# A change to a kernel

A Trainium2 kernel in raw Bass for eight cores. Each change is traced through the code before it is run; then its result is given, and at the end why.

## The inputs

From the reference program:

~~~python
kernel_name = 'mk_adj_preln_d4_adj_r2_ec4d1a'
~~~

The reference program's inputs, by name, type and shape, before any split over the cores:

~~~text
x: float32 [8, 1024, 128]
adj: int32 [8, 1024, 1024]
nodemask: float32 [8, 1024]
L0_gnn_weight: float32 [3, 128, 128]
L0_gnn_w_ih: float32 [384, 128]
L0_gnn_w_hh: float32 [384, 128]
L0_gnn_b_ih: float32 [384]
L0_gnn_b_hh: float32 [384]
L1_gnn_Wq: float32 [128, 128]
L1_gnn_Wk: float32 [128, 128]
L1_gnn_Wv: float32 [128, 128]
L1_gnn_Wo: float32 [128, 128]
L1_gnn_bo: float32 [128]
L2_gnn_W: float32 [128, 128]
L2_gnn_a: float32 [256, 1]
L3_gnn_W: float32 [128, 128]
L3_gnn_a: float32 [256, 1]
~~~

## The kernel

This version passes the check below. Parts that the changes do not touch are left out, as marked.

~~~python
from contextlib import ExitStack
from itertools import zip_longest
import concourse.bass as bass
from concourse import mybir
F32, BF16, F16, I32 = mybir.dt.float32, mybir.dt.bfloat16, mybir.dt.float16, mybir.dt.int32
ACT = mybir.ActivationFunctionType
ALU = mybir.AluOpType
P = 128
G, N, D = 8, 1024, 128
T = N // P
HALF = N // 2
TH = T // 2
LAYERS = 3
HEADS, HD = 8, 16
PAIRS = HEADS // 2
SLOT = 32
Q_BLOCKS = (0, 0, 1, 0, 2, 1)
K_BLOCKS = (0, 1, 0, 2, 0, 1)
ROWS = HD * len(Q_BLOCKS)
PARTS = 3
SLOPE = 0.2
EPS = 1e-5
NO_EDGE = -float(2 ** 100)
LOWEST = -3.0e38
LOW_F2 = -float(2 ** 70)
NEWTON = 3
YBUFS, GBUFS = 8, 4
STEPS = 2 * T
RELUS_AHEAD = 4
TOP_AT = 5
NORM_FIRST = 10
WARM_START, WARM_QKV, WARM_SCORES, WARM_NORM, WARM_HALF, WARM_MAXIMA = 21, 14, 8, 20, 10, 9
WEXT = D + 3
PER_BANK = 3
STAGES = 4
H_SCALE = float(2 ** 12)
PROBS = 16
OW = 132
def build(nc, x, adj, adj_t, nodemask, w0_t, wih_t, whh_t, bih, bhh, wq, wk, wv, wo, wo_last, bo,
          gat_w, gat_wt, gat_a, gat_arep, ident, slot_sum, tile_of_row, out):
    with ExitStack() as ctx:
        def sb(name, shape, dt=F32):
            return ctx.enter_context(nc.sbuf_tensor(name, shape, dt))
        def sem(name):
            return ctx.enter_context(nc.semaphore(name))
        w0t_s = sb("w0t_s", [P, LAYERS, D])
        wih_s = sb("wih_s", [P, 3 * D])
        whh_s = sb("whh_s", [P, 3 * D])
        bih_s = sb("bih_s", [P, 3])
        bhh_s = sb("bhh_s", [P, 3])
        brz_s = sb("brz_s", [P, 3])
        nbz_s = sb("nbz_s", [P, 1])
        wq_s = sb("wq_s", [P, D])
        wk_s = sb("wk_s", [P, D])
        wv_s = sb("wv_s", [P, D])
        wo_s = sb("wo_s", [P, D])
        wo_last_s = sb("wo_last_s", [P, 2, D])
        bo_s = sb("bo_s", [P, D])
        gw_s = sb("gw_s", [P, 2, WEXT])
        ga_s = sb("ga_s", [P, 2, 2])
        warep_s = sb("warep_s", [P, 2, 2, P])
        ident_s = sb("ident_s", [P, P])
        identb_s = sb("identb_s", [P, P], BF16)
        slotsum_s = sb("slotsum_s", [P, P])
        row_tile_s = sb("row_tile_s", [PARTS * TH, TH])
        select_s = sb("select_s", [PARTS * TH, TH, P], BF16)
        alone_col = sb("alone_col", [P, T], BF16)
        alone_row = sb("alone_row", [TH, 2, P], BF16)
        top_parts = sb("top_parts", [P, 2, PARTS * TH], BF16)
        top_row = sb("top_row", [PARTS * TH, 2, P], BF16)
        mask_s = sb("mask_s", [P, T])
        edge01 = sb("edge01", [P, T, N], F16)
        noedge = sb("noedge", [P, T, N], BF16)
        noedge_t = sb("noedge_t", [P, T, N], BF16)
        stage = sb("stage", [P, STAGES, N], I32)
        xs = sb("xs", [P, T, D])
        xn = sb("xn", [P, T, D])
        hT = sb("hT", [P, N])
        stats = sb("stats", [P, T, 6])
        mv = sb("mv", [P, T, 2])
        nt1 = sb("nt1", [P, T]); nt2 = sb("nt2", [P, T]); nt3 = sb("nt3", [P, T])
        seed = sb("seed", [P, T], I32)
        h_parts = sb("h_parts", [P, 2, N], F16)
        work = sb("work", [P, PROBS, HALF])
        q_rows = sb("q_rows", [P, HEADS, N], BF16)
        k_rows = sb("k_rows", [P, HEADS, N], BF16)
        qp = sb("qp", [P, PARTS, N], BF16)
        kp = sb("kp", [P, PARTS, N], BF16)
        vp = sb("vp", [P, T, HEADS, SLOT])
        rowmax = sb("rowmax", [P, PAIRS, 2 * T])
        maxrest = sb("maxrest", [P, 2, 2 * T])
        maxpart = sb("maxpart", [P, 2, PARTS * 2 * T], BF16)
        maxrow = sb("maxrow", [PARTS * 2 * T, 2, P], BF16)
        pvs = sb("pvs", [P, 2, HALF])
        rl = sb("rl", [P, HALF])
        rcp = sb("rcp", [P, 4 * TH])
        ctxn = sb("ctxn", [P, PAIRS, HALF])
        junk = sb("junk", [P, 2, N], BF16)
        wh = sb("wh", [P, T, OW])
        fcol = sb("fcol", [P, T, 3])
        mf2 = sb("mf2", [P, T]); gx = sb("gx", [P, T]); gm = sb("gm", [P, T])
        rinv = sb("rinv", [P, T])
        psum = ctx.enter_context(nc.psum_tensor("banks", [P, 8, HALF], F32))
        halves = (slice(0, HALF), slice(HALF, N))
        quarters = (slice(0, HALF // 2), slice(HALF // 2, HALF))
        def two_banks(k):
            return psum[:, k:k + 2, :].rearrange("p a b -> p (a b)")
        workn = work[:, :, :].rearrange("p (a b) n -> p a (b n)", b=2)
        h_hi, h_lo = (h_parts[:, p, :] for p in range(2))
        garep_s = work[:, 0, :].rearrange("p (k c n) -> p k c n", k=2, c=2)
        gwt_s = work[:, 1, 0:2 * D].rearrange("p (k d) -> p k d", k=2)
        wfold_s = q_rows[:, 0:LAYERS, 0:2 * 3 * D].bitcast(F32)
        result = ctxn[:, 0:2, :].rearrange("p a n -> p (a n)")
        aggT, rT, zT, tT, nT, wT, zhT = (workn[:, k, :] for k in range(1, 8))
        hs = workn[:, 5, :]
        ctx_all = xn[:, :, :].rearrange("p t d -> p (t d)")
        f1row = qp[:, 0:2, :].rearrange("p a n -> p (a n)").bitcast(F32)
        gy, gp = work[:, 0:YBUFS, :], work[:, YBUFS:YBUFS + GBUFS, :]
        gup, gexp = work[:, 12:14, :], work[:, 14:16, :]
        bank_a, bank_b = ((0, 1), (2, 3)), ((2, 3), (0, 1))
        wh_banks = tuple((b[0], b[1], a[0]) for a, b in zip(bank_a, bank_b))
        WH_BANKS = len(wh_banks[0])
        f1_bank, f2_bank = (4, 7), (5, 6)
        last_sums, spread = 7, (4, 5, 6, 7)
        def score_bank(u):
            return (4, 7)[u % 2] if u < T else (4, 7, 5, 6)[u % 4]
        def sums(k, half):
            b = (bank_b, bank_a)[half][k][0]
            return psum[:, b:b + 2, 0:2 * OW].rearrange("p b (t c) -> p b t c", c=OW)
        gru_in, late_in = sem("gru_in"), sem("late_in")
        consts_ready, filled_s, folded, wfold_psum, wfold_ready = (
            sem(n) for n in ("consts_ready", "filled", "folded", "wfold_psum", "wfold_ready"))
        CONSTS, FILLS = 4, 5
        edge_ready = sem("edge_ready")
        x_in, stored = sem("x_in"), sem("stored")
        names = ("chain norm_ready turned hT_ready "
                 "hs_ready hnat_ready hi_ready lo_ready agg_ready aggT_ready hn_ready r_ready "
                 "n_ready z_ready rT_ready zT_ready wT_ready t_ready nT_ready h_ready back_ready "
                 "proj_ready part1_ready rest_ready part2_ready part3_ready rows0_in keys0_in rows_in maxpart_ready maxrow_ready rowmax_done "
                 "slot_ready slot_free v_psum v_ready score_ready prob_ready pv_done pair_saved "
                 "wh_psum wh_ready f2_ready f1_psum f1_ready fcol_saved alone_ready alone_psum alone_saved "
                 "small less_one top_ready top_psum toprow_ready gscore_ready relu_ready arg_ready gprob_ready "
                 "gpv_step gout_ready elu_out result_ready mask_in divided ctx_in rcp_ready spread_ready last_divided wo_ready gfold_ready").split()
        S = {n: sem(n) for n in names}
        stage_in = [sem(f"stage_in{k}") for k in range(STAGES)]
        stage_used = [sem(f"stage_used{k}") for k in range(STAGES)]
        max_in = [sem(f"max_in{hp}") for hp in range(PAIRS)]
        def row_uses(hp):
            return [("row", hp, t, a) for t in range(T) for a in range(2)] + [("max", hp)]
        pair_uses = []
        for hp in range(PAIRS):
            uses = row_uses(hp + 1) if hp + 1 < PAIRS else []
            pair_uses.append(uses + ([("sum", hp - 1)] if hp >= 1 else []))
        slot_order = row_uses(0) + sum(pair_uses, []) + [("sum", PAIRS - 1), ("wo",)]
        slot_at = {u: n for n, u in enumerate(slot_order)}
        def slot_bank(n):
            return 2 * (n % 4) if n < 2 * T else 2 * (n % 2)
        block = ctx.enter_context(nc.Block())
        gru_loads = [(ident_s[:], ident), (wih_s[:], wih_t), (w0t_s[:], w0_t.rearrange("l e d -> e l d")), (whh_s[:], whh_t),
                     (bih_s[:], bih), (bhh_s[:], bhh)]
        late_loads = [(wq_s[:], wq), (wk_s[:], wk), (wv_s[:], wv), (gwt_s, gat_wt), (ga_s[:], gat_a), (garep_s, gat_arep),
                      (wo_s[:], wo), (wo_last_s[:], wo_last), (bo_s[:], bo), (gw_s[:, :, 0:D], gat_w), (slotsum_s[:], slot_sum), (row_tile_s[:], tile_of_row)]
        FIRST_PAIR, OTHER_PAIRS = slice(0, 2), slice(2, HEADS)
        def rows_of(eng, heads, keys, parts, landed):
            blocks, src, dst = ((Q_BLOCKS, qp, q_rows), (K_BLOCKS, kp, k_rows))[keys]
            for part in parts:
                eng.wait_ge(S[("part1_ready", "part2_ready", "part3_ready")[part]], 2 * (keys + 1))
                for n, p in enumerate(blocks):
                    if p == part:
                        eng.dma_start(dst[n * HD:(n + 1) * HD, heads, :], src[HD * heads.start:HD * heads.stop, part, :]
                                      ).then_inc(S[landed], 16)
        @block.sync
        def _(sp):
            sp.dma_start(xs[:, :, :], x.rearrange("(t p) d -> p t d", p=P)).then_inc(x_in, 16)
            for n in range(2 * T):
                k, t = n % STAGES, n % T
                if n == STAGES // 2:
                    sp.wait_ge(gru_in, 16 * len(gru_loads))
                if n >= STAGES:
                    sp.wait_ge(stage_used[k], n // STAGES)
                sp.dma_start(stage[:, k, :], (adj, adj_t)[n // T][t * P:(t + 1) * P, :]).then_inc(stage_in[k], 16)
            sp.dma_start(mask_s[:, :], nodemask).then_inc(S["mask_in"], 16)
            rows_of(sp, FIRST_PAIR, 0, range(PARTS), "rows0_in")
            rows_of(sp, FIRST_PAIR, 1, range(1, PARTS), "rows0_in")
            for keys in range(2):
                rows_of(sp, OTHER_PAIRS, keys, range(PARTS), "rows_in")
            def contexts(hp):
                sp.wait_ge(S["divided"], hp + 1)
                for j in range(4):
                    row = (2 * hp + j // 2) * HD
                    sp.dma_start(ctx_all[row:row + HD, halves[j % 2]], ctxn[SLOT * j:SLOT * j + HD, hp, :]).then_inc(S["ctx_in"], 16)
            for hp in range(PAIRS):
                sp.wait_ge(S["maxrow_ready"], hp + 1)
                for p in range(PARTS):
                    sp.dma_start(q_rows[ROWS + p:ROWS + p + 1, 2 * hp:2 * hp + 2, :],
                                 maxrow[p * 2 * T:(p + 1) * 2 * T, hp % 2, :]).then_inc(max_in[hp], 16)
                if hp >= 2:
                    contexts(hp - 2)
            contexts(PAIRS - 2)
            for h in range(2):
                sp.wait_ge(S["result_ready"], h + 1)
                sp.dma_start(out.rearrange("(t p) d -> p t d", p=P)[:, h * TH:(h + 1) * TH, :],
                             result[:, halves[h]].rearrange("p (t d) -> p t d", t=TH)).then_inc(stored, 16)
            sp.wait_ge(stored, 2 * 16)
        @block.gpsimd
        def _(pool):
            filled = 0
            for dst, value in ((junk[:, 0, 0:HALF], 1.0), (vp[:, :, :, :], 0.0), (vp[:, :, :, HD:HD + 1], 1.0),
                               (k_rows[ROWS:ROWS + SLOT, :, :], -1.0), (wh[:, :, D:OW], 1.0)):
                if filled:
                    pool.wait_ge(filled_s, filled)
                pool.memset(dst, value).then_inc(filled_s, 1)
                filled += 1
            for n in range(T, 2 * T):
                k, t = n % STAGES, n % T
                pool.wait_ge(stage_in[k], 16 * (n // STAGES + 1))
                pool.tensor_scalar(noedge_t[:, t, :], stage[:, k, :], 0.0, NO_EDGE, ALU.is_le, ALU.mult
                                   ).then_inc(stage_used[k], 1)
            rows_of(pool, FIRST_PAIR, 1, (0,), "keys0_in")
            for h in range(2):
                pool.wait_ge(S["norm_ready"], 2 * T + (h + 1) * TH)
                x_h = xs[:, h * TH:(h + 1) * TH, :]
                pool.tensor_scalar(x_h, x_h, 1.0, None, ALU.subtract).then_inc(S["less_one"], 1)
        def stage_tiles_done(eng, upto):
            for k in range(STAGES):
                eng.wait_ge(stage_used[k], (upto - k + STAGES - 1) // STAGES)
        @block.vector
        def _(dve):
            v = nc.vector
            links = [0]
            def link(ins):
                links[0] += 1
                ins.then_inc(S["chain"], 1)
                dve.wait_ge(S["chain"], links[0])
            def chain():
                at = [0]
                def mark(ins):
                    links[0] += 1
                    ins.then_inc(S["chain"], 1)
                    at[0] = links[0]
                def before():
                    dve.wait_ge(S["chain"], at[0])
                return mark, before
            def normalise_steps(h, summed=False):
                ts = range(h * TH, (h + 1) * TH)
                c = slice(h * TH, (h + 1) * TH)
                mark, before = chain()
                if not summed:
                    for t in ts:
                        last = v.bn_stats(stats[:, t, :], xs[:, t, :])
                    mark(last)
                    yield
                    before()
                for t in ts:
                    last = v.bn_aggr(mv[:, t, :], stats[:, t, :])
                mark(last)
                yield
                before()
                mark(v.tensor_scalar(nt1[:, c], mv[:, c, 1], EPS, None, ALU.add))
                yield
                before()
                mark(v.tensor_scalar(seed[:, c], nt1[:, c].bitcast(I32), -0.5, float(0x5F3759DF), ALU.mult, ALU.add))
                y, y_next = seed[:, c].bitcast(F32), nt3[:, c]
                for _ in range(NEWTON):
                    yield
                    before()
                    mark(v.tensor_tensor(nt2[:, c], y, y, ALU.mult))
                    yield
                    before()
                    mark(v.scalar_tensor_tensor(out=nt2[:, c], in0=nt2[:, c], scalar=-0.5, in1=nt1[:, c],
                                                op0=ALU.mult, op1=ALU.mult))
                    yield
                    before()
                    mark(v.scalar_tensor_tensor(out=y_next, in0=nt2[:, c], scalar=1.5, in1=y,
                                                op0=ALU.add, op1=ALU.mult))
                    y, y_next = y_next, y
                yield
                before()
                for t in ts:
                    v.tensor_scalar(xn[:, t, :], xs[:, t, :], mv[:, t, 0:1], y[:, t - h * TH:t - h * TH + 1],
                                    ALU.subtract, ALU.mult).then_inc(S["norm_ready"], 1)
            def normalise(*hs, summed=False):
                for _ in zip_longest(*(normalise_steps(h, summed) for h in hs)):
                    pass
            def flat(tiles, h):
                return tiles[:, h * TH:(h + 1) * TH, :].rearrange("p t d -> p (t d)")
            dve.wait_ge(x_in, 16)
            normalise(0, 1)
            for h in range(2):
                dve.wait_ge(S["norm_ready"], TH * (h + 1))
                v.tensor_scalar(hs[:, halves[h]], flat(xn, h), 0.0, H_SCALE, ALU.max, ALU.mult).then_inc(S["hs_ready"], 1)
            dve.wait_ge(gru_in, 16 * len(gru_loads))
            v.tensor_copy(identb_s[:], ident_s[:]).then_inc(consts_ready, 1)
            v.tensor_tensor(brz_s[:], bih_s[:], bhh_s[:], ALU.add).then_inc(consts_ready, 1)
            dve.wait_ge(consts_ready, 2)
            v.tensor_scalar(nbz_s[:], brz_s[:, 1:2], -1.0, None, ALU.mult).then_inc(consts_ready, 1)
            for t in range(T):
                k = t % STAGES
                dve.wait_ge(stage_in[k], 16 * (t // STAGES + 1))
                v.tensor_scalar(edge01[:, t, :], stage[:, k, :], 0.0, None, ALU.not_equal).then_inc(edge_ready, 1)
                v.tensor_scalar(noedge[:, t, :], stage[:, k, :], 0.0, NO_EDGE, ALU.is_le, ALU.mult).then_inc(stage_used[k], 1)
                if t == 0:
                    for h in range(2):
                        dve.wait_ge(S["hi_ready"], h + 1)
                        v.tensor_tensor(h_lo[:, halves[h]], hs[:, halves[h]], h_hi[:, halves[h]], ALU.subtract
                                        ).then_inc(S["lo_ready"], 1)
            stage_tiles_done(dve, T)
            for l in range(LAYERS):
                for h in range(2):
                    c = halves[h]
                    if l:
                        dve.wait_ge(S["hi_ready"], 2 * l + h + 1)
                        v.scalar_tensor_tensor(out=h_lo[:, c], in0=psum[:, h, :], scalar=H_SCALE, in1=h_hi[:, c],
                                               op0=ALU.mult, op1=ALU.subtract).then_inc(S["lo_ready"], 1)
                for h in range(2):
                    c = halves[h]
                    dve.wait_ge(S["rT_ready"], 2 * l + h + 1)
                    dve.wait_ge(S["hn_ready"], 2 * l + h + 1)
                    link(v.scalar_tensor_tensor(out=tT[:, c], in0=psum[:, h, :], scalar=bhh_s[:, 2:3], in1=rT[:, c],
                                                op0=ALU.add, op1=ALU.mult))
                    dve.wait_ge(S["n_ready"], 2 * l + h + 1)
                    v.tensor_tensor(tT[:, c], psum[:, 2 + h, :], tT[:, c], ALU.add).then_inc(S["t_ready"], 1)
                    dve.wait_ge(S["zT_ready"], 2 * l + h + 1)
                    link(v.tensor_tensor(zhT[:, c], zT[:, c], hT[:, c], ALU.mult))
                    dve.wait_ge(S["nT_ready"], 2 * l + h + 1)
                    dve.wait_ge(S["wT_ready"], 2 * l + h + 1)
                    link(v.tensor_tensor(tT[:, c], nT[:, c], wT[:, c], ALU.mult))
                    v.tensor_tensor(hT[:, c], tT[:, c], zhT[:, c], ALU.add).then_inc(S["h_ready"], 1)
            for h in range(2):
                dve.wait_ge(S["back_ready"], h + 1)
                link(v.tensor_tensor(flat(xs, h), psum[:, h, :], flat(xs, h), ALU.add))
            normalise(0, 1)
            def rest_of(n):
                part, c, scale = (qp, kp)[n // 2], halves[n % 2], (HD ** -0.5, 1.0)[n // 2]
                dve.wait_ge(S["part1_ready"], n + 1)
                v.scalar_tensor_tensor(out=workn[:, n // 2, c], in0=psum[:, n, :], scalar=scale, in1=part[:, 0, c],
                                       op0=ALU.mult, op1=ALU.subtract).then_inc(S["rest_ready"], 1)
            def third_of(n):
                part, c = (qp, kp)[n // 2], halves[n % 2]
                dve.wait_ge(S["part2_ready"], n + 1)
                v.tensor_tensor(part[:, 2, c], workn[:, n // 2, c], part[:, 1, c], ALU.subtract).then_inc(S["part3_ready"], 1)
            for n in range(4):
                rest_of(n)
            for n in range(4):
                third_of(n)
            dve.wait_ge(late_in, 16 * len(late_loads))
            v.tensor_copy(select_s[:], row_tile_s[:, :, None].to_broadcast([PARTS * TH, TH, P])).then_inc(consts_ready, 1)
            def empty(use):
                n, kind = slot_at[use], use[0]
                bank = slot_bank(n)
                dve.wait_ge(S["slot_ready"], n + 1)
                if kind == "row":
                    _, hp, t, a = use
                    if n >= 2:
                        dve.wait_ge(S["slot_free"], n - 1)
                    v.tensor_tensor_reduce(junk[:, n % 2, :], two_banks(bank), noedge[:, t, :], 1.0, LOWEST,
                                           ALU.add, ALU.max, rowmax[:, hp, a * T + t:a * T + t + 1]
                                           ).then_inc(S["slot_free"], 1)
                elif kind == "max":
                    hp = use[1]
                    if hp >= 2:
                        dve.wait_ge(max_in[hp - 2], 16 * PARTS)
                    v.tensor_copy(maxrow[:, hp % 2, :], psum[0:PARTS * 2 * T, bank, :].bitcast(BF16)[:, 0:P]
                                  ).then_inc(S["slot_free"], 1)
                    dve.wait_ge(S["slot_free"], n + 1)
                    dve.sem_inc(S["maxrow_ready"], 1)
                elif kind == "sum":
                    hp = use[1]
                    if hp:
                        dve.wait_ge(S["slot_free"], slot_at[("sum", hp - 1)] + 1)
                    link(v.reciprocal(rl[:], psum[:, bank, :]))
                    v.tensor_tensor(ctxn[:, hp, :], pvs[:, hp % 2, :], rl[:], ALU.mult).then_inc(S["slot_free"], 1)
                    dve.wait_ge(S["slot_free"], n + 1)
                    dve.sem_inc(S["divided"], 1)
            def last_contexts():
                n = slot_at[("sum", PAIRS - 1)]
                hp = PAIRS - 1
                dve.wait_ge(S["slot_ready"], n + 1)
                link(v.reciprocal(rcp[:], psum[:, last_sums, 0:4 * TH]))
                v.tensor_copy(rl[:].rearrange("p (c r) -> p c r", r=SLOT), rcp[:, :, None].to_broadcast([P, 4 * TH, SLOT])
                              ).then_inc(S["rcp_ready"], 1)
                def divide(i):
                    c = slice(i * P, (i + 1) * P)
                    dve.wait_ge(S["spread_ready"], i + 1)
                    v.tensor_tensor(ctxn[:, hp, c], pvs[:, hp % 2, c], psum[:, spread[i], 0:P], ALU.mult).then_inc(S["last_divided"], 1)
                def add(i):
                    dve.wait_ge(S["wo_ready"], i + 1)
                    x_i = xs[:, i:T:TH, :]
                    link(v.tensor_tensor(x_i, psum[:, i, 0:2 * P].rearrange("p (h d) -> p h d", h=2), x_i, ALU.add))
                    for t in (i, i + TH):
                        last = v.bn_stats(stats[:, t, :], xs[:, t, :])
                    return last
                for i in range(TH):
                    divide(i)
                for i in range(TH):
                    last = add(i)
                link(last)
            def cut_maxima(hp):
                c = [maxpart[:, hp % 2, p * 2 * T:(p + 1) * 2 * T] for p in range(PARTS)]
                rest = maxrest[:, hp % 2, :]
                dve.wait_ge(S["slot_free"], slot_at[("row", hp, T - 1, 1)] + 1)
                link(v.tensor_copy(c[0], rowmax[:, hp, :]))
                link(v.tensor_tensor(rest, rowmax[:, hp, :], c[0], ALU.subtract))
                link(v.tensor_copy(c[1], rest))
                v.tensor_tensor(c[2], rest, c[1], ALU.subtract).then_inc(S["maxpart_ready"], 1)
            for use in slot_order[:-2]:
                if use[0] == "max":
                    cut_maxima(use[1])
                empty(use)
            dve.wait_ge(S["slot_free"], slot_at[("row", 0, T - 1, 1)] + 1)
            v.tensor_scalar(alone_col[:], rowmax[:, 0, 0:T], NO_EDGE / 2, NO_EDGE, ALU.is_lt, ALU.mult
                            ).then_inc(S["alone_ready"], 1)
            link(v.tensor_tensor(xs[:, :, :], xs[:, :, :], bo_s[:, None, :].to_broadcast([P, T, D]), ALU.add))
            last_contexts()
            normalise(0, 1, summed=True)
            for k in range(2):
                def row_maxima(t):
                    v.tensor_tensor_reduce(junk[:, t % 2, :], two_banks(f2_bank[0]), noedge[:, t, :], 1.0, LOW_F2,
                                           ALU.add, ALU.max, mf2[:, t:t + 1]).then_inc(S["rowmax_done"], 1)
                def maxima(half):
                    c = slice(half * TH, (half + 1) * TH)
                    part = [top_parts[:, half, p * TH:(p + 1) * TH] for p in range(PARTS)]
                    dve.wait_ge(S["rowmax_done"], k * T + (half + 1) * TH)
                    dve.wait_ge(S["fcol_saved"], WH_BANKS * (k + 1))
                    v.tensor_scalar(gm[:, c], mf2[:, c], SLOPE, None, ALU.mult).then_inc(S["small"], 1)
                    link(v.scalar_tensor_tensor(out=gx[:, c], in0=mf2[:, c], scalar=1.0 - SLOPE, in1=fcol[:, c, 0],
                                                op0=ALU.mult, op1=ALU.add))
                    dve.wait_ge(S["small"], 2 * k + half + 1)
                    link(v.scalar_tensor_tensor(out=gx[:, c], in0=gx[:, c], scalar=0.0, in1=gm[:, c], op0=ALU.max, op1=ALU.add))
                    link(v.tensor_copy(part[0], gx[:, c]))
                    link(v.tensor_tensor(gx[:, c], gx[:, c], part[0], ALU.subtract))
                    link(v.tensor_copy(part[1], gx[:, c]))
                    v.tensor_tensor(part[2], gx[:, c], part[1], ALU.subtract).then_inc(S["top_ready"], 1)
                def exponent(u):
                    dve.wait_ge(S["gscore_ready"], k * STEPS + u + 1)
                    dve.wait_ge(S["relu_ready"], k * STEPS + u + 1)
                    y = gy[:, u % YBUFS, :]
                    v.scalar_tensor_tensor(out=y, in0=psum[:, score_bank(u), :], scalar=fcol[:, u % T, 2:3], in1=y,
                                           op0=ALU.add, op1=ALU.add).then_inc(S["arg_ready"], 1)
                def epilogue_steps(half):
                    c = slice(half * TH, (half + 1) * TH)
                    o = sums(k, half)
                    mark, before = chain()
                    dve.wait_ge(S["gpv_step"], k * STEPS + (half + 1) * T)
                    mark(v.reciprocal(rinv[:, c].rearrange("p (b t) -> p b t", b=2), o[:, :, :, D]))
                    yield
                    before()
                    if k == 0:
                        dve.wait_ge(S["mask_in"], 16)
                        mark(v.tensor_tensor(rinv[:, c], rinv[:, c], mask_s[:, c], ALU.mult))
                        yield
                        before()
                    for b in range(2):
                        last = v.tensor_tensor(gup[:, half, b * 2 * D:(b + 1) * 2 * D].rearrange("p (t d) -> p t d", t=2),
                                               o[:, b, :, 0:D], rinv[:, half * TH + 2 * b:half * TH + 2 * b + 2, None].to_broadcast([P, 2, D]),
                                               ALU.mult)
                    last.then_inc(S["gout_ready"], 1)
                    yield
                    dve.wait_ge(S["gout_ready"], 2 * k + half + 1)
                    x_h = flat(xs, half)
                    if k == 0:
                        dve.wait_ge(S["less_one"], half + 1)
                        mark(v.scalar_tensor_tensor(out=x_h, in0=gup[:, half, :], scalar=0.0, in1=x_h, op0=ALU.max, op1=ALU.add))
                        yield
                        before()
                        dve.wait_ge(S["elu_out"], half + 1)
                        mark(v.scalar_tensor_tensor(out=x_h, in0=gexp[:, half, :], scalar=1.0, in1=x_h, op0=ALU.min, op1=ALU.add))
                        yield
                        before()
                    else:
                        v.scalar_tensor_tensor(out=result[:, halves[half]], in0=gup[:, half, :], scalar=0.0, in1=x_h,
                                               op0=ALU.max, op1=ALU.add).then_inc(S["result_ready"], 1)
                dve.wait_ge(S["f2_ready"], 2 * (k + 1))
                for t in range(TH):
# ... lines 475 to 482 left out
                for u in range(STEPS):
# ... lines 484 to 490 left out
                    elif u == T + 4:
                        for _ in range(3 if k == 0 else 2):
                            next(first_half, None)
                    elif u in (T + 5, T + 6):
                        next(first_half, None)
                for _ in first_half:
                    pass
                next_norm = normalise_steps(0) if k == 0 else iter(())
                for _ in range(NORM_FIRST):
                    next(next_norm, None)
                for _ in zip_longest(next_norm, epilogue_steps(1)):
                    pass
# ... lines 503 to 505 left out
        def _(act):
            a = nc.scalar
            def turn_in(k, banks=(0, 1), hs=(0, 1)):
                for h in hs:
                    act.wait_ge(S["turned"], 2 * k + h + 1)
                    a.activation(hT[:, h * HALF:(h + 1) * HALF], psum[:, banks[h], :], ACT.Relu).then_inc(S["hT_ready"], 1)
            for loads, landed in ((gru_loads, gru_in), (late_loads, late_in)):
                for dst, src in loads:
                    act.dma_start(dst, src).then_inc(landed, 16)
            for h in range(2):
                act.wait_ge(S["hs_ready"], h + 1)
                a.copy(h_hi[:, halves[h]], hs[:, halves[h]]).then_inc(S["hi_ready"], 1)
            turn_in(0)
            act.wait_ge(wfold_psum, 1)
            for l in range(LAYERS):
                a.copy(wfold_s[:, l, :], psum[:, 4 + l, 0:3 * D]).then_inc(wfold_ready, 1)
            act.wait_ge(consts_ready, 3)
            act.wait_ge(filled_s, FILLS)
            for l in range(LAYERS):
                if l:
# ... lines 526 to 548 left out
            def first_of(n):
                act.wait_ge(S["proj_ready"], n + 1)
                a.activation((qp, kp)[n // 2][:, 0, halves[n % 2]], psum[:, n, :], ACT.Copy,
                             scale=(HD ** -0.5, 1.0)[n // 2]).then_inc(S["part1_ready"], 1)
            def second_of(n):
                act.wait_ge(S["rest_ready"], n + 1)
                a.copy((qp, kp)[n // 2][:, 1, halves[n % 2]], workn[:, n // 2, halves[n % 2]]).then_inc(S["part2_ready"], 1)
# ... lines 556 to 559 left out
            act.wait_ge(S["v_psum"], 2)
            a.copy(vp[:, :, :, 0:HD], two_banks(4).rearrange("p (t h d) -> p t h d", t=T, h=HEADS)).then_inc(S["v_ready"], 1)
            for hp in range(PAIRS):
                for u in range(4 * T):
# ... lines 564 to 579 left out
            for k in range(2):
                turn_in(2 + k, bank_a[k], (0, 1) if k == 0 else (1,))
                def projected(b):
                    tiles = slice(b * PER_BANK, min((b + 1) * PER_BANK, T))
                    n = tiles.stop - tiles.start
                    return tiles, psum[:, wh_banks[k][b], 0:n * WEXT].rearrange("p (t c) -> p t c", c=WEXT)
                def columns(b):
                    act.wait_ge(S["wh_psum"], WH_BANKS * k + b + 1)
                    tiles, o = projected(b)
                    a.copy(fcol[:, tiles, :], o[:, :, D:WEXT]).then_inc(S["fcol_saved"], 1)
                def states(b):
                    tiles, o = projected(b)
                    a.copy(wh[:, tiles, 0:D], o[:, :, 0:D]).then_inc(S["wh_ready"], 1)
# ... lines 593 to 595 left out
                def relu(u):
                    if u >= YBUFS:
                        act.wait_ge(S["gprob_ready"], k * STEPS + u - YBUFS + 1)
                    a.activation(gy[:, u % YBUFS, :], f1row[:, halves[u // T]], ACT.Relu, bias=fcol[:, u % T, 1:2]
                                 ).then_inc(S["relu_ready"], 1)
                def top_rows(half):
                    act.wait_ge(S["top_psum"], 2 * k + half + 1)
                    a.copy(top_row[:, half, :], psum[0:PARTS * TH, bank_a[k][1], :].bitcast(BF16)[:, 0:P]
                           ).then_inc(S["toprow_ready"], 1)
# ... lines 605 to 635 left out
        def _(pe):
            mm = nc.tensor.matmul
            def keep_warm(n, bank, source=edge01[:, 0, :]):
                for _ in range(n):
                    mm(psum[:, bank, :], source[:, 0:P], source[:, 0:HALF], start=True, stop=True)
            def turn_out(k, banks=(0, 1), hs=(0, 1)):
                for h in hs:
                    for t in range(TH):
                        pe.wait_ge(S["norm_ready"], k * T + h * TH + t + 1)
                        last = nc.tensor.transpose(psum[:, banks[h], t * P:(t + 1) * P], xn[:, h * TH + t, :], ident_s[:])
                    last.then_inc(S["turned"], 1)
            pe.wait_ge(filled_s, 1)
            keep_warm(WARM_START, 2, junk[:, 0, :])
            pe.wait_ge(gru_in, 16 * len(gru_loads))
            for l in range(LAYERS):
# ... lines 651 to 653 left out
            def tiles_of(h):
                return range(h * TH, (h + 1) * TH)
            def natural(l, h):
                pe.wait_ge(S["h_ready"], 2 * (l - 1) + h + 1)
                for t in range(TH):
                    last = nc.tensor.transpose(psum[:, h, t * P:(t + 1) * P],
                                               hT[:, (h * TH + t) * P:(h * TH + t + 1) * P], ident_s[:])
                return last
            def state_gates(h):
                for gate in range(2):
                    mm(psum[:, 4 + 2 * gate + h, :], whh_s[:, gate * D:(gate + 1) * D], hT[:, halves[h]], start=True, stop=False)
            def aggregate(l, sources, targets):
                for m, ready in ((h_hi, "hi_ready"), (h_lo, "lo_ready")):
                    for s in sources:
                        pe.wait_ge(S[ready], 2 * l + s // TH + 1)
                        if l == 0:
                            pe.wait_ge(edge_ready, s + 1)
                        for h in targets:
                            last = mm(psum[:, 2 + h, :], m[:, s * P:(s + 1) * P], edge01[:, s, halves[h]],
                                      start=(m is h_hi and s == 0), stop=(m is h_lo and s == T - 1))
                return last
            def input_gates(l, h):
                c = halves[h]
                pe.wait_ge(S["lo_ready"], 2 * l + h + 1)
                mm(psum[:, h, :], whh_s[:, 2 * D:3 * D], hT[:, c], start=True, stop=True).then_inc(S["hn_ready"], 1)
                pe.wait_ge(S["aggT_ready"], 2 * l + h + 1)
                mm(psum[:, 4 + h, :], wfold_s[:, l, 0:D], aggT[:, c], start=False, stop=True).then_inc(S["r_ready"], 1)
                mm(psum[:, 2 + h, :], wfold_s[:, l, 2 * D:3 * D], aggT[:, c], start=True, stop=True).then_inc(S["n_ready"], 1)
                mm(psum[:, 6 + h, :], wfold_s[:, l, D:2 * D], aggT[:, c], start=False, stop=True).then_inc(S["z_ready"], 1)
            for l in range(LAYERS):
                if l == 0:
                    pe.wait_ge(wfold_ready, LAYERS)
                    for h in range(2):
                        pe.wait_ge(S["hT_ready"], h + 1)
                        state_gates(h)
                    for s in range(T - 1):
# ... lines 690 to 710 left out
            def slots_free(n):
                before = [m for m in range(n) if slot_bank(m) == slot_bank(n)]
                if before:
                    pe.wait_ge(S["slot_free"], before[-1] + 1)
            def fill(use):
                n, kind = slot_at[use], use[0]
# ... lines 717 to 731 left out
            def project():
                rows = (PAIRS - 1) * 2 * HD
                for use in slot_order[-2:]:
                    slots_free(slot_at[use])
                pe.wait_ge(S["ctx_in"], 16 * 4 * (PAIRS - 1))
                for t in range(T):
                    mm(psum[:, t % TH, t // TH * P:(t // TH + 1) * P], ctx_all[0:rows, t * P:(t + 1) * P], wo_s[0:rows, :],
                       start=(t < TH), stop=False, skip_group_check=True)
# ... lines 740 to 756 left out
            def values():
                for h in range(2):
                    for t in range(TH):
                        last = mm(psum[:, 4 + h, t * P:(t + 1) * P], hT[:, (h * TH + t) * P:(h * TH + t + 1) * P],
                                  wv_s[:], start=True, stop=True)
                    last.then_inc(S["v_psum"], 1)
            def scores(hp, kt, js):
                for j in js:
                    n = 4 * (T * hp + kt) + j
                    if n >= 3:
                        pe.wait_ge(S["prob_ready"], n - 2)
                    mm(psum[:, 4 + n % 3, :], identb_s[:], noedge_t[:, kt, (j % 2) * HALF:(j % 2 + 1) * HALF],
                       start=True, stop=False)
                    mm(psum[:, 4 + n % 3, :], k_rows[0:ROWS + PARTS, 2 * hp + j // 2, kt * P:(kt + 1) * P],
                       q_rows[0:ROWS + PARTS, 2 * hp + j // 2, (j % 2) * HALF:(j % 2 + 1) * HALF],
                       start=False, stop=True).then_inc(S["score_ready"], 1)
            def context(hp, kt):
                n = T * hp + kt
                pe.wait_ge(S["prob_ready"], 4 * n + 4)
                if kt == 0 and hp >= 1:
                    pe.wait_ge(S["pair_saved"], hp)
                for j in range(4):
                    last = mm(psum[SLOT * j:SLOT * (j + 1), 7, :], vp[:, kt, 2 * hp + j // 2, :],
                              work[:, (4 * n + j) % PROBS, :], start=(kt == 0), stop=(kt == T - 1))
                last.then_inc(S["pv_done"], 1)
            for b, w in enumerate((wq_s, wk_s)):
                for h in range(2):
                    if b == 0:
                        pe.wait_ge(S["hT_ready"], 2 + h + 1)
                    mm(psum[:, 2 * b + h, :], w[:], hT[:, h * HALF:(h + 1) * HALF], start=True, stop=True
                       ).then_inc(S["proj_ready"], 1)
            values()
            pe.wait_ge(S["rest_ready"], 4)
            pe.wait_ge(S["v_ready"], 1)
            pe.wait_ge(S["gfold_ready"], 2 * 4)
            pe.wait_ge(consts_ready, CONSTS)
            pe.wait_ge(filled_s, FILLS)
            pe.wait_ge(S["rows0_in"], 16 * (len(Q_BLOCKS) + len(K_BLOCKS) - K_BLOCKS.count(0)))
            pe.wait_ge(S["keys0_in"], 16 * K_BLOCKS.count(0))
# ... lines 796 to 802 left out
                def row():
                    if rows:
                        fill(rows.pop(0))
# ... lines 806 to 833 left out
            for k in range(2):
                a_banks = bank_a[k]
                def less_rows(bank, rows):
                    n = rows.shape[0]
                    for i in range(TH):
                        last = mm(psum[:, bank, i * P:(i + 1) * P], select_s[0:n, i, :], rows,
                                  start=False, stop=True, skip_group_check=True)
                    return last
                def columns_of(f, bank, h):
                    return mm(psum[:, bank, :], warep_s[:, k, f, :], hT[:, halves[h]], start=True, stop=(f == 1), skip_group_check=True)
                def f2_of(h):
                    pe.wait_ge(S["hT_ready"], 2 * (2 + k) + h + 1)
                    columns_of(1, f2_bank[h], h).then_inc(S["f2_ready"], 1)
                def f1_of(h):
                    pe.wait_ge(S["alone_saved"], 1)
                    columns_of(0, f1_bank[h], h)
                    less_rows(f1_bank[h], alone_row[:, h, :]).then_inc(S["f1_psum"], 1)
# ... lines 851 to 885 left out
                def top_rows(half):
                    pe.wait_ge(S["top_ready"], 2 * k + half + 1)
                    nc.tensor.transpose(psum[0:PARTS * TH, a_banks[1], :].bitcast(BF16)[:, 0:P],
                                        top_parts[:, half, :], identb_s[:]).then_inc(S["top_psum"], 1)
# ... lines 890 to 909 left out
def kernel(x, adj, nodemask, L0_gnn_weight, L0_gnn_w_ih, L0_gnn_w_hh, L0_gnn_b_ih, L0_gnn_b_hh,
# ... lines 911 to 914 left out
    def by_row(w):
        heads = w.reshape(D, HEADS, HD).transpose(0, 2, 1)
        return np.concatenate([heads[:, :, :2].reshape(D, 2 * HD), heads[:, :, 2:].reshape(D, D - 2 * HD)], axis=1)
    def last_rows(w):
        o = np.zeros((2, 2, 2, SLOT, D), w.dtype)
        for b in range(2):
            o[b, :, b, :HD] = w.reshape(PAIRS, 2, HD, D)[PAIRS - 1]
        return o.reshape(2, P, D).transpose(1, 0, 2)
    f32 = np.float32
    row = np.arange(P)
    tile_of_row = -(row[:PARTS * TH, None] % TH == row[None, :TH]).astype(f32)
    slot_sum = ((row[:, None] % SLOT == HD) & (row[:, None] // SLOT == row[None, :] // SLOT)).astype(f32)
    x, adj, nodemask = np.asarray(x), np.asarray(adj), np.asarray(nodemask)
    gat_a = [np.asarray(a).reshape(2, D) for a in (L2_gnn_a, L3_gnn_a)]
    arrays = {
# ... lines 930 to 934 left out
        "wv": np.asarray(L1_gnn_Wv), "wo": np.asarray(L1_gnn_Wo), "wo_last": last_rows(np.asarray(L1_gnn_Wo)),
        "bo": np.repeat(np.asarray(L1_gnn_bo)[None, :], P, axis=0),
        "gat_w": np.stack([np.asarray(L2_gnn_W), np.asarray(L3_gnn_W)], axis=1),
        "gat_wt": np.stack([np.asarray(L2_gnn_W).T, np.asarray(L3_gnn_W).T], axis=1),
        "gat_a": np.stack([a.T for a in gat_a], axis=1),
        "gat_arep": np.repeat(np.stack([a.T for a in gat_a], axis=1)[..., None], P, axis=3),
        "ident": np.eye(P, dtype=f32), "slot_sum": slot_sum, "tile_of_row": tile_of_row,
    }
# ... lines 943 to 945 left out
    for name, a in arrays.items():
# ... lines 947 to 949 left out
        args.append(nc.dram_tensor("in_" + name, shape, mybir.dt.from_np(a.dtype), kind="ExternalInput").ap())
    out = nc.dram_tensor("out", (N, D), F32, kind="ExternalOutput").ap()
# ... lines 952 to 955 left out
~~~

## The check

Each version is built for the chip and then run in the instruction-level simulator with its race detector on. The run must end, and the outputs must be finite and agree with the reference within bounds. A version can fail by a data race, a semaphore race, a deadlock, NaN or inf, wrong values, a read of memory that it has not written, or a refusal by the build. The simulator fills memory that was never written with NaN and refuses most reads of bytes that still belong to an earlier tile. The race detector takes semaphore waits and drains, with what follows from them, as order. Queue order serves between TensorE's matmuls and transposes, except in the row-tile case below; on another engine it does not order a compute instruction's write after an earlier compute instruction's read, whatever the distance. It also counts as data races, when nothing orders them, two engines on one PSUM bank and 32-partition quadrant, reads included; two matmuls from different row tiles of one tiling mode into one bank and quadrant; and two Pool instructions in which different Q7 cores both read or both write the same 16 partitions, the cores being counted from each operand's start partition. A wait on an engine's compute instruction covers its earlier compute instructions. Most reads of SBUF or PSUM bytes last written under another tensor's name are refused, padding included.

## Change 1, to the kernel above

~~~diff
--- before.py
+++ after.py
@@ -23,12 +23,11 @@
 NO_EDGE = -float(2 ** 100)
 LOWEST = -3.0e38
 LOW_F2 = -float(2 ** 70)
-NEWTON = 3
 YBUFS, GBUFS = 8, 4
 STEPS = 2 * T
 RELUS_AHEAD = 4
 TOP_AT = 5
-NORM_FIRST = 10
+NORM_FIRST = 3
 WARM_START, WARM_QKV, WARM_SCORES, WARM_NORM, WARM_HALF, WARM_MAXIMA = 21, 14, 8, 20, 10, 9
 WEXT = D + 3
 PER_BANK = 3
@@ -78,8 +77,9 @@
         hT = sb("hT", [P, N])
         stats = sb("stats", [P, T, 6])
         mv = sb("mv", [P, T, 2])
-        nt1 = sb("nt1", [P, T]); nt2 = sb("nt2", [P, T]); nt3 = sb("nt3", [P, T])
-        seed = sb("seed", [P, T], I32)
+        rstd = sb("rstd", [P, T])
+        var = sb("var", [P, T])
+        minus_half = sb("minus_half", [P, T])
         h_parts = sb("h_parts", [P, 2, N], F16)
         work = sb("work", [P, PROBS, HALF])
         q_rows = sb("q_rows", [P, HEADS, N], BF16)
@@ -130,10 +130,10 @@
         gru_in, late_in = sem("gru_in"), sem("late_in")
         consts_ready, filled_s, folded, wfold_psum, wfold_ready = (
             sem(n) for n in ("consts_ready", "filled", "folded", "wfold_psum", "wfold_ready"))
-        CONSTS, FILLS = 4, 5
+        CONSTS, FILLS = 4, 6
         edge_ready = sem("edge_ready")
         x_in, stored = sem("x_in"), sem("stored")
-        names = ("chain norm_ready turned hT_ready "
+        names = ("chain var_ready rstd_ready norm_ready turned hT_ready "
                  "hs_ready hnat_ready hi_ready lo_ready agg_ready aggT_ready hn_ready r_ready "
                  "n_ready z_ready rT_ready zT_ready wT_ready t_ready nT_ready h_ready back_ready "
                  "proj_ready part1_ready rest_ready part2_ready part3_ready rows0_in keys0_in rows_in maxpart_ready maxrow_ready rowmax_done "
@@ -204,11 +204,21 @@
             sp.wait_ge(stored, 2 * 16)
         @block.gpsimd
         def _(pool):
-            filled = 0
-            for dst, value in ((junk[:, 0, 0:HALF], 1.0), (vp[:, :, :, :], 0.0), (vp[:, :, :, HD:HD + 1], 1.0),
+            norms = [0]
+            def deviations(*hs):
+                for h in hs:
+                    c = slice(h * TH, (h + 1) * TH)
+                    norms[0] += 1
+                    pool.wait_ge(S["var_ready"], norms[0])
+                    pool.tensor_tensor(rstd[:, c], var[:, c], minus_half[:, c], ALU.pow).then_inc(S["rstd_ready"], 1)
+            pool.memset(junk[:, 0, 0:HALF], 1.0).then_inc(filled_s, 1)
+            pool.memset(minus_half[:], -0.5).then_inc(filled_s, 1)
+            pool.wait_ge(filled_s, 2)
+            deviations(0, 1)
+            filled = 2
+            for dst, value in ((vp[:, :, :, :], 0.0), (vp[:, :, :, HD:HD + 1], 1.0),
                                (k_rows[ROWS:ROWS + SLOT, :, :], -1.0), (wh[:, :, D:OW], 1.0)):
-                if filled:
-                    pool.wait_ge(filled_s, filled)
+                pool.wait_ge(filled_s, filled)
                 pool.memset(dst, value).then_inc(filled_s, 1)
                 filled += 1
             for n in range(T, 2 * T):
@@ -216,11 +226,14 @@
                 pool.wait_ge(stage_in[k], 16 * (n // STAGES + 1))
                 pool.tensor_scalar(noedge_t[:, t, :], stage[:, k, :], 0.0, NO_EDGE, ALU.is_le, ALU.mult
                                    ).then_inc(stage_used[k], 1)
+            deviations(0, 1)
             rows_of(pool, FIRST_PAIR, 1, (0,), "keys0_in")
+            deviations(0, 1)
             for h in range(2):
                 pool.wait_ge(S["norm_ready"], 2 * T + (h + 1) * TH)
                 x_h = xs[:, h * TH:(h + 1) * TH, :]
                 pool.tensor_scalar(x_h, x_h, 1.0, None, ALU.subtract).then_inc(S["less_one"], 1)
+            deviations(0, 1)
         def stage_tiles_done(eng, upto):
             for k in range(STAGES):
                 eng.wait_ge(stage_used[k], (upto - k + STAGES - 1) // STAGES)
@@ -241,6 +254,7 @@
                 def before():
                     dve.wait_ge(S["chain"], at[0])
                 return mark, before
+            norms = [0]
             def normalise_steps(h, summed=False):
                 ts = range(h * TH, (h + 1) * TH)
                 c = slice(h * TH, (h + 1) * TH)
@@ -256,28 +270,13 @@
                 mark(last)
                 yield
                 before()
-                mark(v.tensor_scalar(nt1[:, c], mv[:, c, 1], EPS, None, ALU.add))
+                v.tensor_scalar(var[:, c], mv[:, c, 1], EPS, None, ALU.add).then_inc(S["var_ready"], 1)
+                norms[0] += 1
+                n = norms[0]
                 yield
-                before()
-                mark(v.tensor_scalar(seed[:, c], nt1[:, c].bitcast(I32), -0.5, float(0x5F3759DF), ALU.mult, ALU.add))
-                y, y_next = seed[:, c].bitcast(F32), nt3[:, c]
-                for _ in range(NEWTON):
-                    yield
-                    before()
-                    mark(v.tensor_tensor(nt2[:, c], y, y, ALU.mult))
-                    yield
-                    before()
-                    mark(v.scalar_tensor_tensor(out=nt2[:, c], in0=nt2[:, c], scalar=-0.5, in1=nt1[:, c],
-                                                op0=ALU.mult, op1=ALU.mult))
-                    yield
-                    before()
-                    mark(v.scalar_tensor_tensor(out=y_next, in0=nt2[:, c], scalar=1.5, in1=y,
-                                                op0=ALU.add, op1=ALU.mult))
-                    y, y_next = y_next, y
-                yield
-                before()
+                dve.wait_ge(S["rstd_ready"], n)
                 for t in ts:
-                    v.tensor_scalar(xn[:, t, :], xs[:, t, :], mv[:, t, 0:1], y[:, t - h * TH:t - h * TH + 1],
+                    v.tensor_scalar(xn[:, t, :], xs[:, t, :], mv[:, t, 0:1], rstd[:, t:t + 1],
                                     ALU.subtract, ALU.mult).then_inc(S["norm_ready"], 1)
             def normalise(*hs, summed=False):
                 for _ in zip_longest(*(normalise_steps(h, summed) for h in hs)):
~~~

### Trace

1. The diff in order.
   - Constants: `NEWTON` goes; `NORM_FIRST` goes from 10 to 3.
   - Buffers: `nt1`, `nt2`, `nt3` and `seed` go; `rstd`, `var` and `minus_half`, each [P, T] F32, come.
   - Semaphores: `FILLS` goes from 5 to 6; `var_ready` and `rstd_ready` are new.
   - Pool head: `deviations`, the memsets of `junk` and `minus_half`, a wait for 2, `deviations(0, 1)`, then four memsets.
   - Pool tail: three more `deviations(0, 1)`, after the `noedge_t` loop, after `rows_of`, and after the `less_one` loop.
   - DVE: `normalise_steps` writes `var`, increments `var_ready`, waits on `rstd_ready` and uses `rstd[:, t:t + 1]`; the Newton chain goes.

2. Space and names. Four tensors of 32 bytes per partition leave and three come, so space shrinks. No printed line outside the replaced block uses `nt1`, `nt2`, `nt3`, `seed` or `NEWTON`.

3. Fill counts. `junk` gives 1, `minus_half` gives 2, and `filled` restarts at 2. The first `vp` memset waits for 2 and gives 3; the second waits for 3 and gives 4; `k_rows` waits for 4 and gives 5; `wh` waits for 5 and gives 6. ACT and PE wait for `FILLS` = 6, which is the final value.

4. Could PE's `pe.wait_ge(filled_s, 1)` be met by the `minus_half` memset while `junk` is unwritten, now that no wait separates the two? Both increments come from the one Pool engine. Each instruction completes when all eight cores are done, and the Trainium skill (the GPSIMD reference) states that each core starts the next instruction after its share of the current one. Under the check, the increments of an engine's compute instructions are covered in order, so value 1 means the `junk` memset. The two memsets write different bytes and both start at partition 0, so each core keeps to its own 16 partitions.

5. Does `pow` read a filled `minus_half`? `pool.wait_ge(filled_s, 2)` stands before the first `deviations`, and nothing later writes `minus_half`. `var[:, c]` is written by `v.tensor_scalar(var[:, c], mv[:, c, 1], EPS, None, ALU.add).then_inc(S["var_ready"], 1)` before Pool's wait passes. No NaN-filled byte is read.

6. Core mapping. `k_rows[ROWS:ROWS + SLOT]` starts at partition 96, so cores 0 and 1 serve 96 to 127, while the `pow` instructions serve those partitions with cores 6 and 7. Before `k_rows`, Pool waits for `filled_s` 4, the second `vp` memset, which follows the two `pow` instructions and covers them. After it, `wh` waits for 5. The new instructions are therefore ordered on both sides of the shifted one. Later `pow`, `noedge_t` and `less_one` operands all start at partition 0.

7. Is the operand set legal? `tensor_tensor` on Pool takes two F32 SBUF inputs of [128, 4] and an F32 SBUF output; no PSUM is involved. The Trainium skill does not say whether the Pool form accepts `ALU.pow`. Both exponent and base are tensors, the form `tensor_tensor` expects, and nothing printed forbids the operation. This remains a residual doubt about the build.

8. Values. `var` is variance plus `EPS`, at least about 1e-5, so raising it to -0.5 gives a finite value of at most about 316. The old chain computed the same reciprocal square root after three Newton steps. The index moves from `y[:, t - h * TH:...]`, a view starting at `h * TH`, to `rstd[:, t:t + 1]`, the same column. For t = 5, h = 1, the old one was column 1 of the view at 4, which is column 5.

9. Numbering, first call. `normalise(0, 1)` interleaves: h = 0 takes n = 1, h = 1 takes n = 2. Pool's `deviations(0, 1)` waits for 1 and writes half 0, then waits for 2 and writes half 1. DVE waits for `rstd_ready` 1, then 2. Calls two and three use 3, 4 and 5, 6 likewise. In the last, half 0 takes 7, and half 1 would take 8 in lines 503 to 505, which are left out; Pool's order 0 then 1 agrees with that.

10. Deadlock, call one. DVE needs only `x_in` before `var_ready`; Pool needs only its own two memsets. PE's start needs `filled_s` 1, given before Pool blocks. ACT's wait for 6 comes after `hs_ready` and `turn_in(0)`, which depend on DVE's normalisation; that no longer waits on anything but Pool's two `pow`.

11. Call two. Pool reaches it after the eight `noedge_t` tiles, whose stages depend on SP loads and DVE's tile loop, both ahead of the GRU. DVE reaches it after `back_ready`. The `rows_of` wait for `part1_ready` 4 follows call two in data flow, and Pool issues `rows_of` after it.

12. Call three. It sits before the `less_one` loop, which waits for `norm_ready` 20 and 24. Those are increments 17 to 24 of call three, so a `less_one` placed first would have blocked; here the order is right. The preceding Pool work needs no later DVE step.

13. Call four. With `NORM_FIRST` = 3, the three `next` calls run stats, aggr and `var`, whose increment makes 7. The old generator had more steps left after 10; the new one has one. Then `zip_longest(next_norm, epilogue_steps(1))` waits for `rstd_ready` 7 before the second epilogue. Pool has only to finish `less_one`, which depends on call three, already done because the first epilogue waited for `less_one`. No cycle forms.

14. Earlier `xn` write in call four. The half 0 writes now precede `epilogue_steps(1)`. The last readers of `xn` were PE's transposes of call three, which feed `turned`, ACT's `hT_ready`, and then the projections whose results DVE has consumed through `f2_ready`. The write is ordered after them. `xs` half 0 was completed through `mark` and `before()` around the bn steps.

15. Reuse of `var` and `rstd`. DVE rewrites `var` half 0 in call two after having waited for `rstd_ready`, which covers Pool's read. Pool rewrites `rstd` after `var_ready` 3, an increment by a DVE instruction after the earlier `xn` operations on the same engine; a wait on it covers those reads. Within a call the halves occupy separate columns.

16. Removed waits. The old `before()` ahead of the `xn` writes ordered the Newton result, and `rstd_ready` now carries that. The `mv` read by the `xn` operations was ordered by the `before()` after `bn_aggr`, which remains. `chain` values stay consistent, since each `mark` still takes the next link and only DVE increments it.

17. Weighing. No race, cycle, wrong index or unwritten read was found. The riskiest new access is Pool's rewrite of `rstd` against DVE's earlier reads, closed by `pool.wait_ge(S["var_ready"], norms[0])`. The remaining doubts are `ALU.pow` on Pool at the build and the left-out lines 503 to 505. The forecast is that the version passes.

Verdict before the run: it passes the check (chance of passing: 85 in 100).

### Result

The version passed the check. It also gave the right result on a Trainium2 chip.

## Why change 1 passed

A near version read memory that it had not written, or went out of bounds:

~~~text
RuntimeError: Attempt to read data for sbuf tensor minus_half (id: 42) accessed memory that's uninitialized
~~~

From that version to this one:

~~~diff
--- before.py
+++ after.py
@@ -28,5 +28,5 @@
 RELUS_AHEAD = 4
 TOP_AT = 5
-NORM_FIRST = 2
+NORM_FIRST = 3
 WARM_START, WARM_QKV, WARM_SCORES, WARM_NORM, WARM_HALF, WARM_MAXIMA = 21, 14, 8, 20, 10, 9
 WEXT = D + 3
@@ -79,4 +79,5 @@
         mv = sb("mv", [P, T, 2])
         rstd = sb("rstd", [P, T])
+        var = sb("var", [P, T])
         minus_half = sb("minus_half", [P, T])
         h_parts = sb("h_parts", [P, 2, N], F16)
@@ -130,5 +131,5 @@
         consts_ready, filled_s, folded, wfold_psum, wfold_ready = (
             sem(n) for n in ("consts_ready", "filled", "folded", "wfold_psum", "wfold_ready"))
-        CONSTS, FILLS = 4, 5
+        CONSTS, FILLS = 4, 6
         edge_ready = sem("edge_ready")
         x_in, stored = sem("x_in"), sem("stored")
@@ -210,8 +211,10 @@
                     norms[0] += 1
                     pool.wait_ge(S["var_ready"], norms[0])
-                    pool.tensor_tensor(rstd[:, c], mv[:, c, 1], minus_half[:, c], ALU.pow).then_inc(S["rstd_ready"], 1)
+                    pool.tensor_tensor(rstd[:, c], var[:, c], minus_half[:, c], ALU.pow).then_inc(S["rstd_ready"], 1)
             pool.memset(junk[:, 0, 0:HALF], 1.0).then_inc(filled_s, 1)
+            pool.memset(minus_half[:], -0.5).then_inc(filled_s, 1)
+            pool.wait_ge(filled_s, 2)
             deviations(0, 1)
-            filled = 1
+            filled = 2
             for dst, value in ((vp[:, :, :, :], 0.0), (vp[:, :, :, HD:HD + 1], 1.0),
                                (k_rows[ROWS:ROWS + SLOT, :, :], -1.0), (wh[:, :, D:OW], 1.0)):
@@ -265,5 +268,8 @@
                 for t in ts:
                     last = v.bn_aggr(mv[:, t, :], stats[:, t, :])
-                last.then_inc(S["var_ready"], 1)
+                mark(last)
+                yield
+                before()
+                v.tensor_scalar(var[:, c], mv[:, c, 1], EPS, None, ALU.add).then_inc(S["var_ready"], 1)
                 norms[0] += 1
                 n = norms[0]
~~~

The easiest place to break was Pool's new `pool.tensor_tensor(rstd[:, c], var[:, c], minus_half[:, c], ALU.pow)`: its exponent tensor must be filled before the first read. `pool.memset(minus_half[:], -0.5).then_inc(filled_s, 1)` fills all [P, T], and `pool.wait_ge(filled_s, 2)` holds Pool until both memsets are complete before `deviations(0, 1)`.

The near version allocates `minus_half` and uses it as the exponent of its `pow`, whose base there is `mv[:, c, 1]`, but has no memset of it and starts with `filled = 1`. Its message names `sbuf tensor minus_half` as uninitialized, which pins the missing memset. The rule, that unwritten memory may as a rule not be read, is the check's and the message's.

The other input is guarded by `pool.wait_ge(S["var_ready"], norms[0])`, and `rstd` is consumed only after `dve.wait_ge(S["rstd_ready"], n)`. Pool's rewrite of `rstd` follows a later `var_ready`, which covers DVE's earlier reads. The four `deviations(0, 1)` calls stand in the order in which the norms occur; the third precedes the `less_one` loop, which needs that norm's `norm_ready`.

The trace in hindsight. The forecast was right. Step 5 decided it: memset, wait for 2, then `pow`.

Step 10 is false in "no longer waits on anything but Pool's two `pow`": normalisation still waits on `x_in` and on its own chain.

Step 13 is false in "already done because the first epilogue waited for `less_one`": that wait is for 1, which needs `norm_ready` 20; the second `less_one` needs 24, from call three, which DVE issued earlier without waiting on Pool's later work. No cycle follows either way.

Step 14 is false in "around the bn steps": the `mark` and `before()` there order `stats` and `mv`. The writes of `xs` half 0 are ordered by the last `mark` and `before()` of the first epilogue, which `for _ in first_half:` runs to its end before the next norm starts.

Steps 9 and 17 touch left-out lines 503 to 505. The run settles the doubt of step 7: Pool accepts `ALU.pow` here, and the chip gave the right result.

To carry over. When a computation moves to another engine with a new constant tensor, check that the constant is written, and waited for, before the first instruction that reads it, and that the fill counts follow.
